# A change to a kernel

A Trainium2 kernel in raw Bass. Each change is traced through the code before it is run; then its result is given, and at the end why.

## The inputs

The reference program's inputs, by name, type and shape:

~~~text
x: float32 [16, 256, 512]
ctx_2048: float32 [16, 256, 512]
L0_xattn_ssm_kernel: float32 [32, 512]
L0_xattn_D: float32 [32]
L0_ffn_router_w: float32 [512, 8]
L0_ffn_Wa: float32 [8, 512, 128]
L0_ffn_Wb: float32 [8, 128, 512]
~~~

## The kernel

This version passes the check below. Parts that the changes do not touch are left out, as marked.

~~~python
from contextlib import ExitStack
import concourse.bass as bass
from concourse import mybir
F32 = mybir.dt.float32
F32R = mybir.dt.float32r
ALU = mybir.AluOpType
ACT = mybir.ActivationFunctionType
AX_X = mybir.AxisListType.X
P = 128
B = 16
HD = 8
H = 32
L = 512
NB = L // P
HALF = 2
BH = B // HALF
CH = HD * BH
REC = 36 * BH
D4 = 3 * CH
D0 = D4 + CH // 2
QREC = REC + 3 * BH
CREC = CH + 3 * BH
NREC = NB * HALF
G = 4
NG = H // G
HEADS = 2
E = 8
RANK = 128
# ... lines 29 to 31 left out
PARTS = [(0, 0), (0, 1), (1, 0)]
TH = HEADS * P
USES = E + HEADS
# ... lines 35 to 37 left out
def head(g, s):
    return g * G + s
def loads(g, s, ring):
    return g * (G // ring) + s // ring + 1
def before(g, s, n):
    return isinstance(g, int) and head(g, s) < n
def exists(g, s):
    return not isinstance(g, int) or 0 <= head(g, s) < H
def half_no(g, j):
    return HEADS * g + j
def half_exists(g, j):
    return not isinstance(g, int) or 0 <= half_no(g, j) < H // HEADS
def half_before(g, j, n):
    return isinstance(g, int) and half_no(g, j) < n
def tile(j, i):
    return (HEADS * j + i) % G
def expert_steps(g, s, r):
    j, p = s // HEADS, s % HEADS * NB + r
# ... lines 56 to 80 stand in the diff
        toep = [sb(f"toep{k}", [P, 2, L], F32R) for k in range(2)]
        csum4 = sb("csum4", [P, NREC, CH // 2])
        csum2 = sb("csum2", [P, NREC, CH // 4])
# ... lines 84 to 92 stand in the diff
        w = sb("w", [P, NREC, REC])
        att = sb("att", [P, NREC, CH])
        kp = w[0:H].rearrange("p n c -> p (n c)")[:, 0:PAD]
# ... lines 96 to 110 stand in the diff
        red = sb("red", [P, 6, HEADS])
        ex = sb("ex", [P, HEADS, E])
# ... lines 113 to 137 stand in the diff
        s_x2, s_mo2, s_dev2, s_ve2 = sem("x2_ready"), sem("mean_steps2"), sem("deviations2"), sem("var_eps2")
        s_rs2, s_nn0, s_nn, s_rl = sem("rstd2_ready"), sem("length_part"), sem("squared_length"), sem("rlength_ready")
        s_res, s_xn, s_xT, s_xev = sem("residual_kept"), sem("xn_ready"), sem("xn_transposed"), sem("xn_high")
# ... lines 141 to 149 stand in the diff
            group(1)
            with eng.Fori(2, NG - 1) as g:
                group(g)
            group(NG - 1)
            group(NG)
        @block.sync
# ... lines 156 to 166 stand in the diff
                if not before(g, s, 2):
                    sp.wait_ge(s_y, NB * (head(g, s) - 1))
                for k in range(2):
                    sp.dma_start(toep[k][:, s % 2, :].bitcast(F32), bass.AP(padded[k].tensor, head(g, s) * PAD + 1, [[1, P], [1, L]]))\
                        .then_inc(s_t[s % 2], 16)
            load_x(0, 0)
            sp.dma_start(cst[:], consts).then_inc(s_const, 16)
            load_c(0, 0)
            sp.dma_start(kp[:, P:PAD], taps).then_inc(s_taps, 16)
            sp.dma_start(skips[:], skip).then_inc(s_taps, 16)
            load_x(0, 1)
            load_c(0, 1)
# ... lines 179 to 198 stand in the diff
                    if exists(g, s + 1):
                        load_toeplitz(g, s + 1)
                    if exists(g, s + 2):
# ... lines 202 to 211 stand in the diff
                k = tile(j, i)
                sp.wait_ge(s_eu, USES * half_no(g, j) + E + i + 1)
                sp.dma_start(out_t[head(g, HEADS * j + i)], res[:, k, :]).then_inc(s_out[k], 16)
            run(sp, group)
            store(NG, -1, 1)
            for i in range(G):
                sp.wait_ge(s_out[i], 16 * NG)
        @block.gpsimd
# ... lines 220 to 231 stand in the diff
                pool.wait_ge(s_cs, 3 * h + 2)
# ... lines 233 to 240 stand in the diff
                for d in (1, 2, 3):
                    nc.gpsimd.tensor_tensor(q[:, :, (d - 1) * CH:d * CH], q[:, :, D0:D0 + CH],
                                            q[:, :, D0 + d * BH:D0 + d * BH + CH], ALU.add).then_inc(s_qs, 1)
                nc.gpsimd.tensor_tensor(q[:, :, D4:D0], q[:, :, D0:D0 + 32], q[:, :, D0 + 32:D0 + 64], ALU.add)\
                    .then_inc(s_qs, 1)
            def lengths(g, s):
# ... lines 247 to 260 stand in the diff
            def group(g):
                for s in range(G):
                    if exists(g, s + 1):
                        prep(g, s + 1)
                    if exists(g, s - 1):
# ... lines 266 to 271 stand in the diff
            def q_out(g, s):
                h = head(g, s)
                act.wait_ge(s_qT, h + 1)
                if not before(g, s, 2):
                    act.wait_ge(s_wt, NB * (h - 1))
                src = t_ps[:].rearrange("p (n c) -> p n c", n=NREC)
                nc.scalar.copy(qs[:, s % 2, :, D0:D0 + CH], src).then_inc(s_qev, 1)
                nc.scalar.copy(qs[:, s % 2, :, REC:QREC], src[:, :, 0:3 * BH]).then_inc(s_qev, 1)
            def moments(row, h, k, total, nmean, dev, steps, done):
                nc.scalar.activation(junk[:], row, ACT.Copy, accum_out=total[:, k:k + 1]).then_inc(steps, 1)
                act.wait_ge(steps, 2 * h + 1)
                nc.scalar.mul(nmean[:, k:k + 1], total[:, k:k + 1], -1.0 / L).then_inc(steps, 1)
                act.wait_ge(steps, 2 * h + 2)
                nc.scalar.activation(junk[:], row, ACT.Square, bias=nmean[:, k:k + 1], accum_out=dev[:, k:k + 1])\
                    .then_inc(done, 1)
            def moments1(g, s):
                h, k = head(g, s), s % 2
                act.wait_ge(s_x[s % G], 16 * loads(g, s, G))
                if not before(g, s, 2):
                    act.wait_ge(s_qn, h - 1)
                if not before(g, s, 3):
                    act.wait_ge(s_dev2, h - 2)
                elif h:
                    act.wait_ge(s_dev1, h)
                moments(x_in[:, s % G, :], h, k, total1, nmean1, dev1, s_mo1, s_dev1)
            def moments2(g, s):
# ... lines 298 to 320 stand in the diff
                    act.wait_ge(s_e, USES * (half_no(g, j) - 2) + E)
                nc.scalar.copy(xn_t[0][:, j % 2, :, i * P:(i + 1) * P], m_ps[:].rearrange("p (c t) -> p c t", c=NB))\
                    .then_inc(s_xev, 1)
            def exponentials(g, j):
                act.wait_ge(s_rt, ROUTE * half_no(g, j) + 3)
                nc.scalar.activation(ex[:], lg[:, 1], ACT.Exp).then_inc(s_ex, 1)
# ... lines 327 to 333 stand in the diff
            def copy_weights(g, j, e):
                u = half_no(g, j)
                act.wait_ge(s_e, USES * u + e + 1)
# ... lines 337 to 342 stand in the diff
            def back(step, g, s, *n):
                if half_exists(g, s // HEADS - 2):
                    step(g, s // HEADS - 2, *n)
            def even_head(g, s):
                if exists(g, s + 1):
                    moments1(g, s + 1)
# ... lines 349 to 371 stand in the diff
                front(exponentials, g, s)
                if exists(g, s + 1):
                    split_pairs(g, s + 1)
                    q_out(g, s + 1)
                front(combine_high, g, s)
# ... lines 377 to 390 stand in the diff
        @block.tensor
        def _(pe):
            def transpose_blocks(out, block_of, done):
                for n in range(NB):
                    turned = pe.matmul(out[:, n * P:(n + 1) * P], block_of(n), ident, start=(n == 0),
                                       stop=(n == NB - 1), is_transpose=True, skip_group_check=True)
                turned.then_inc(done, 1)
            def turn_q(g, s):
                h = head(g, s)
                pe.wait_ge(s_qn, h + 1)
                if not before(g, s, 2):
                    pe.wait_ge(s_x2, h - 1)
                transpose_blocks(t_ps, lambda n: qn[:, n * P:(n + 1) * P], s_qT)
            def convolve(g, s, r):
                h = head(g, s)
                if r == 0:
                    pe.wait_ge(s_t[s % 2], 32 * loads(g, s, 2))
                    pe.wait_ge(s_pair, h + 1)
                if not (before(g, s, 1) and r < 2):
                    pe.wait_ge(s_wt, NB * h + r - 1)
                for f in range(HALF):
                    for n in range(r + 1):
                        for a, b in PARTS:
                            product = pe.matmul(y_ps[r % 2][f][:, 0:REC], toep[a][:, s % 2, (r - n) * P:(r - n + 1) * P],
                                                pair[b][:, s % 2, n * HALF + f, :], start=(n == 0 and (a, b) == PARTS[0]),
                                                stop=(n == r and (a, b) == PARTS[-1]))
                product.then_inc(s_y, 1)
            def turn_attention(g, s):
                h = head(g, s)
                pe.wait_ge(s_sum, SUMS * (h + 1))
                pe.wait_ge(s_qev, 2 * min(h + 2, H) if isinstance(g, int) else 2 * (h + 2))
                transpose_blocks(t_ps, lambda n: att[:, n * HALF:(n + 1) * HALF, :], s_att)
            def turn_x(g, j, i):
                n = half_no(g, j) * HEADS + i
                pe.wait_ge(s_xn, n + 1)
                if i > 0:
# ... lines 427 to 437 stand in the diff
                            product = pe.matmul(m_ps[:, i * E:(i + 1) * E], xn_t[a][:, j % 2, n, i * P:(i + 1) * P],
                                                wr[b][:, n, :], start=(i == 0 and n == 0 and (a, b) == PARTS[0]),
                                                stop=(i == HEADS - 1 and n == NB - 1 and (a, b) == PARTS[-1]),
                                                skip_group_check=True)
                product.then_inc(s_lg, 1)
            def turn_combine(u):
                pe.wait_ge(s_rt, ROUTE * (u + 1))
                for i in range(HEADS):
                    turned = pe.matmul(m_ps[0:E, i * P:(i + 1) * P], comb[:, i, :], ident, start=(i == 0),
                                       stop=(i == HEADS - 1), is_transpose=True, skip_group_check=True)
                turned.then_inc(s_cT, 1)
            def expert_bank(g, j, use):
                if use >= 2 or not half_before(g, j, 1):
                    pe.wait_ge(s_eu, USES * half_no(g, j) + use - 1)
            def hidden(g, j, e):
# ... lines 453 to 462 stand in the diff
                                            stop=(c == NB - 1 and (a, b) == PARTS[-1]), skip_group_check=True)
                product.then_inc(s_e, 1)
# ... lines 465 to 477 stand in the diff
                for what, j, n in expert_steps(g, s, r):
                    if what == "T":
                        turn_x(g, j, n)
                    if what == "L":
                        logits(g, j)
                    if what == "R":
                        turn_combine(half_no(g, j))
                    if what == "S":
                        hidden(g, j, n)
                    if what == "O":
                        outputs(g, j, *n)
            def group(g):
                for s in range(G):
                    for r in range(NB):
                        if exists(g, s):
                            convolve(g, s, r)
                        if r == 1 and exists(g, s - 1):
                            turn_attention(g, s - 1)
                        if r == 2 and exists(g, s + 1):
                            turn_q(g, s + 1)
                        experts(g, s, r)
            pe.wait_ge(s_const, 16)
            turn_q(0, 0)
            run(pe, group)
        @block.vector
        def _(dve):
# ... lines 504 to 542 stand in the diff
                if r == 0:
                    dve.wait_ge(s_qs, NB * (h + 1))
                    if not before(g, s, 1):
                        dve.wait_ge(s_sum, SUMS * h)
                for f in range(HALF):
                    n = r * HALF + f
                    weighted = nc.vector.tensor_tensor(w[:, n, :], y_ps[r % 2][f][:, 0:REC], qs[:, s % 2, n, 0:REC], ALU.mult)
                weighted.then_inc(s_wt, 1)
            def sum_pairs(g, s, part):
                h = head(g, s)
                a = w[:, :, D0:REC]
                a2 = a.rearrange("p n (t c) -> p n t c", t=2)
                first = SUMS * h
                def add(out, in0, in1, after):
                    if after:
                        dve.wait_ge(s_sum, first + after)
                    nc.vector.tensor_tensor(out, in0, in1, ALU.add).then_inc(s_sum, 1)
# ... lines 560 to 583 stand in the diff
                dve.wait_ge(s_rs2, h + 1)
                nc.vector.scalar_tensor_tensor(nn[:, i:i + 1], rstd2[:, i:i + 1], rstd2[:, i:i + 1], dev2[:, i:i + 1],
# ... lines 586 to 598 stand in the diff
                nc.vector.tensor_tensor(xn_t[1][:, j % 2, :, cols], m_ps[:].rearrange("p (c t) -> p c t", c=NB),
                                        xn_t[0][:, j % 2, :, cols].bitcast(F32), ALU.subtract).then_inc(s_xlo, 1)
            def scale_logits(g, j):
                u, k = half_no(g, j), tile(j, 0)
                dve.wait_ge(s_lg, u + 1)
                dve.wait_ge(s_rl, HEADS * (u + 1))
                nc.vector.tensor_tensor(lg[:, 0], m_ps[:, 0:HEADS * E].rearrange("p (i e) -> p i e", i=HEADS),
                                        rlen[:, k:k + HEADS].unsqueeze(2).to_broadcast([P, HEADS, E]), ALU.mult)\
                    .then_inc(s_rt, 1)
            def route(g, j):
# ... lines 609 to 611 left out
                done = [1]
                wide = lambda a: a.unsqueeze(2).to_broadcast([P, HEADS, E])
                lower = preference.unsqueeze(1).to_broadcast([P, HEADS, E])
                def step(ins):
                    done[0] += 1
                    ins.then_inc(s_rt, 1)
                    dve.wait_ge(s_rt, first + done[0])
# ... lines 619 to 630 left out
                step(nc.vector.tensor_tensor(lg[:, 0], lg[:, 3], lg[:, 4], ALU.add))
                dve.wait_ge(s_ex, u + 1)
                step(nc.vector.tensor_tensor(lg[:, 5], ex[:], lg[:, 0], ALU.mult))
                step(nc.vector.reduce_sum(red[:, 4], lg[:, 5], AX_X))
                step(nc.vector.reciprocal(red[:, 5], red[:, 4]))
                step(nc.vector.tensor_tensor(comb[:], lg[:, 5], wide(red[:, 5]), ALU.mult))
            def combine_low(g, j):
                u = half_no(g, j)
                dve.wait_ge(s_cH, u + 1)
                nc.vector.tensor_tensor(comb_t[32:32 + E, :], m_ps[0:E, 0:TH], comb_t[0:E, :].bitcast(F32), ALU.subtract)\
# ... lines 641 to 647 stand in the diff
                dve.wait_ge(s_e, USES * half_no(g, j) + E + i + 1)
                dve.wait_ge(s_res, head(g, HEADS * j + i) + 1)
                nc.vector.tensor_tensor(res[:, k, :], e_ps[i][:], res[:, k, :], ALU.add).then_inc(s_eu, 1)
            nc.vector.memset(kp[:, 0:P], 0.0)
            dve.wait_ge(s_taps, 32)
            nc.vector.tensor_tensor(kp[:, P:P + 1], kp[:, P:P + 1], skips[:], ALU.add).then_inc(s_padd, 1)
            dve.wait_ge(s_padd, 1)
            nc.vector.tensor_copy(kpp[0], kp).then_inc(s_padd, 1)
# ... lines 656 to 665 stand in the diff
            def back(step, g, s, *n):
                if half_exists(g, s // HEADS - 2):
                    step(g, s // HEADS - 2, *n)
            def even_head(g, s):
                this, following, preceding = exists(g, s), exists(g, s + 1), exists(g, s - 1)
                if following:
                    var_eps(head(g, s + 1), (s + 1) % 2, dev1, ve1, s_dev1, s_ve1)
                if preceding:
                    sum_pairs(g, s - 1, 2)
                if this:
                    weigh(g, s, 0)
# ... lines 677 to 704 stand in the diff
                back(weigh_hidden, g, s, 6)
                if this:
                    sum_pairs(g, s, 1)
                back(weigh_hidden, g, s, 7)
                front(xn_low, g, s, 1)
            def odd_head(g, s):
                this, following, preceding = exists(g, s), exists(g, s + 1), exists(g, s - 1)
                if following:
# ... lines 713 to 729 stand in the diff
                if this:
                    weigh(g, s, 2)
                back(finish, g, s, 0)
                if following:
                    split_pairs(g, s + 1)
                front(combine_low, g, s)
# ... lines 736 to 738 left out
                    sum_pairs(g, s, 1)
                back(finish, g, s, 1)
# ... lines 741 to 755 stand in the diff
    import concourse.bacc as bacc
    from concourse.bass_utils import run_bass_kernel_spmd
    x_t = np.asarray(x).reshape(HALF, BH, H, HD, L).transpose(2, 0, 3, 1, 4).reshape(H, P, L)
    c = np.asarray(ctx_2048).reshape(HALF, BH, H, HD, NB, P)[..., ::-1].transpose(2, 5, 4, 0, 3, 1)
# ... lines 760 to 766 stand in the diff
           "w_r": np.asarray(L0_ffn_router_w), "w_a": np.asarray(L0_ffn_Wa), "w_b": np.asarray(L0_ffn_Wb),
           "consts": consts, "select": select}
    nc = bacc.Bacc("TRN2", target_bir_lowering=False, num_devices=1)
    arrays, args = {}, []
    for name, a in ins.items():
        a = np.ascontiguousarray(a)
        arrays[f"in_{name}_dram"] = a
        args.append(nc.dram_tensor(f"in_{name}_dram", a.shape, mybir.dt.from_np(a.dtype), kind="ExternalInput").ap())
    args.append(nc.dram_tensor("out_dram", [H, P, L], F32, kind="ExternalOutput").ap())
# ... lines 776 to 779 left out
~~~

## The check

Each version is built for the chip and then run in the instruction-level simulator with its race detector on. The run must end, and the outputs must be finite and agree with the reference within bounds. A version can fail by a data race, a semaphore race, a deadlock, NaN or inf, wrong values, a read of memory that it has not written, or a refusal by the build. The simulator fills memory that was never written with NaN and refuses most reads of bytes that still belong to an earlier tile.

## Change 1, to the kernel above

~~~diff
--- before.py
+++ after.py
@@ -56,25 +56,29 @@
     back = [(what, j - 2, n) for what, n in BACK[p]] if half_exists(g, j - 2) else []
     front = [(what, j - 1, n) for what, n in FRONT[p]] if half_exists(g, j - 1) else []
     return back + front
-SUMS = 10
+SUMS = 9
 ROUTE = 17
 def build(nc, x_t, c_t, taps, skip, w_r, w_a, w_b, consts, select, out_t):
     padded = [nc.dram_tensor(f"padded_taps_{part}", [H, PAD], F32, kind="Internal").ap() for part in ("high", "low")]
     with ExitStack() as ctx:
         def sb(name, shape, dt=F32):
             return ctx.enter_context(nc.sbuf_tensor(name, shape, dt))
+        def parts(name, shape):
+            high = sb(name + "_high", shape, F32R)
+            place = nc.sbuf_base
+            low = sb(name + "_low", shape, F32R)
+            return (high, low), nc.alloc_sbuf_tensor_at(name, shape, F32, offset=place)
         def sem(name):
             return ctx.enter_context(nc.semaphore(name))
         def bank(name):
             return ctx.enter_context(nc.psum_tensor(name, [P, 512], F32))
         cst = sb("cst", [P, P + E])
         ident, preference = cst[:, 0:P], cst[:, P:P + E]
-        sel = sb("sel", [40, E, P], F32R)
+        ones_f, ones = sb("ones_f", [40, E]), sb("ones", [40, E], F32R)
         minus_half = sb("minus_half", [P, G])
-        wa = [sb(f"wa{k}", [P, NB, E, RANK], F32R) for k in range(2)]
-        wb = sb("wb", [P, E, L])
-        wr_f = sb("wr_f", [P, NB, E])
-        wr = [sb(f"wr{k}", [P, NB, E], F32R) for k in range(2)]
+        wa, wa_f = parts("wa", [P, NB, E, RANK])
+        wb, wb_f = parts("wb", [P, E, L])
+        wr, wr_f = parts("wr", [P, NB, E])
         skips = sb("skips", [H, 1])
         x_in = sb("x_in", [P, G, L])
         c_in = sb("c_in", [P, 2, NREC, CREC])
@@ -84,9 +88,7 @@
         half = sb("half", [P, NREC, BH])
         csum1 = sb("csum1", [P, NREC, BH])
         csum = sb("csum", [P, NREC, BH])
-        cdiff = sb("cdiff", [P, NREC, CH])
-        prod = sb("prod", [P, NREC, REC])
-        pair = [sb(f"pair{k}", [P, 2, NREC, REC], F32R) for k in range(2)]
+        pair, prod = parts("pair", [P, 2, NREC, REC])
         kpp = [pair[k][0:H, 1].rearrange("p n c -> p (n c)")[:, 0:PAD] for k in range(2)]
         qn = sb("qn", [P, L])
         qs = sb("qs", [P, 2, NREC, QREC])
@@ -96,15 +98,14 @@
         junk = sb("junk", [P, L])
         total1, nmean1, dev1 = sb("total1", [P, 2]), sb("nmean1", [P, 2]), sb("dev1", [P, 2])
         ve1 = sb("ve1", [P, 2])
-        rstd1 = sb("rstd1", [P, 2])
-        x2 = sb("x2", [P, G, L])
+        rstd1, shift1 = sb("rstd1", [P, 2]), sb("shift1", [P, 2])
         total2, nmean2, dev2 = sb("total2", [P, G]), sb("nmean2", [P, G]), sb("dev2", [P, G])
         ve2 = sb("ve2", [P, G])
-        rstd2 = sb("rstd2", [P, G])
+        rstd2, shift2 = sb("rstd2", [P, G]), sb("shift2", [P, G])
         nn = sb("nn", [P, G])
         nn2 = sb("nn2", [P, G])
         rlen = sb("rlen", [P, G])
-        xn = sb("xn", [P, 2, L])
+        xn = sb("xn", [P, L])
         xn_t = [sb(f"xn_t{k}", [P, 2, NB, TH], F32R) for k in range(2)]
         res = sb("res", [P, G, L])
         lg = sb("lg", [P, 6, HEADS, E])
@@ -113,25 +114,25 @@
         comb = sb("comb", [P, HEADS, E])
         comb_t = sb("comb_t", [40, TH], F32R)
         cw = sb("cw", [P, 2, TH])
-        hs = sb("hs", [P, E, TH])
-        wa_f = hs[:].rearrange("p e t -> p (e t)")
-        sel_f = res[0:40].rearrange("p i l -> p (i l)")[:, 0:E * P]
+        hs, hw = parts("hidden", [P, E, TH])
         y_ps = [[bank(f"y{i}{f}") for f in range(HALF)] for i in range(2)]
         t_ps = bank("t_ps")
         m_ps = bank("m_ps")
         e_ps = [bank("e0"), bank("e1")]
-        s_const, s_w, s_taps = sem("const_loaded"), sem("weights_loaded"), sem("taps_loaded")
+        s_const, s_taps = sem("const_loaded"), sem("taps_loaded")
         s_pad0, s_padd, s_padw = sem("pad_zeroed"), sem("padded_steps"), sem("padded_written")
-        s_stage, s_wah, s_wal = sem("weights_staged"), sem("weights_high"), sem("weights_low")
-        s_wrh, s_wrl = sem("router_high"), sem("router_low")
-        s_wb = sem("output_weights_loaded")
+        s_high, s_low = sem("weights_high"), sem("weights_low")
+        s_load = [sem(f"weights_loaded{k}") for k in range(NB + 3)]
+        s_ones, s_sel = sem("ones_loaded"), sem("ones_rounded")
         s_x = [sem(f"x_loaded{i}") for i in range(G)]
         s_c = [sem(f"c_loaded{i}") for i in range(2)]
         s_t = [sem(f"toep_loaded{i}") for i in range(2)]
-        s_sel, s_selr, s_half = sem("comb_rows_zeroed"), sem("select_rounded"), sem("minus_half_ready")
+        s_zero, s_half = sem("comb_rows_zeroed"), sem("halves_ready")
         s_mo1, s_dev1, s_ve1, s_rstd1 = sem("mean_steps1"), sem("deviations1"), sem("var_eps1"), sem("rstd1_ready")
         s_cs, s_csum, s_cd, s_pair = sem("channel_sum_steps"), sem("channel_sum"), sem("channel_diff"), sem("pairs_ready")
         s_prod, s_ph = sem("products"), sem("pairs_high")
+        s_sh1, s_sh2 = sem("shift1_ready"), sem("shift2_ready")
+        s_d23 = sem("part_sums")
         s_qn, s_qT, s_qev, s_qs = sem("q_normed"), sem("q_transposed"), sem("q_evacuated"), sem("q_sums")
         s_y, s_wt = sem("conv_done"), sem("weighted")
         s_sum, s_att = sem("sum_steps"), sem("att_transposed")
@@ -141,9 +142,12 @@
         s_xlo = sem("xn_low")
         s_lg, s_rt, s_ex = sem("logits"), sem("routing_steps"), sem("exp_done")
         s_cT, s_cH, s_cL = sem("combine_transposed"), sem("combine_high"), sem("combine_low")
-        s_cc = sem("combine_copied")
+        s_cc, s_hh, s_hl = sem("combine_copied"), sem("hidden_high"), sem("hidden_low")
         s_e, s_eu = sem("expert_done"), sem("expert_used")
         s_out = [sem(f"stored{i}") for i in range(G)]
+        weights = [[k[:] for k in (*wr, wr_f)]] + [[k[:, c] for k in (*wa, wa_f)] for c in range(NB)]
+        weights += [[k[:, n:n + E // 2] for k in (*wb, wb_f)] for n in (0, E // 2)]
+        WEIGHTS = [(0, 1), (2, 3), (4,), (5, 6)]
         block = ctx.enter_context(nc.Block())
         def run(eng, group):
             group(0)
@@ -156,11 +160,12 @@
         def _(sp):
             def load_x(g, s):
                 if not before(g, s, G):
-                    sp.wait_ge(s_x2, head(g, s - G) + 1)
+                    sp.wait_ge(s_res, head(g, s) - G + 1)
+                    sp.wait_ge(s_xn, head(g, s) - G + 1)
                 sp.dma_start(x_in[:, s % G, :], x_t[head(g, s)]).then_inc(s_x[s % G], 16)
             def load_c(g, s):
                 if not before(g, s, 2):
-                    sp.wait_ge(s_prod, 2 * (head(g, s) - 1))
+                    sp.wait_ge(s_prod, head(g, s) - 1)
                 sp.dma_start(c_in[:, s % 2], c_t[head(g, s)].rearrange("p (n c) -> p n c", n=NREC))\
                     .then_inc(s_c[s % 2], 16)
             def load_toeplitz(g, s):
@@ -179,20 +184,17 @@
             sp.wait_ge(s_padd, 3)
             for k in range(2):
                 sp.dma_start(padded[k], kpp[k].bitcast(F32)).then_inc(s_padw, 16)
-            load_x(0, 2)
-            sp.dma_start(sel_f, select).then_inc(s_w, 16)
-            sp.dma_start(wr_f[:], w_r.rearrange("(c p) e -> p c e", p=P)).then_inc(s_w, 16)
+            sp.dma_start(ones_f[:], select).then_inc(s_ones, 16)
+            sp.dma_start(wr_f[:], w_r.rearrange("(c p) e -> p c e", p=P)).then_inc(s_load[0], 16)
             sp.wait_ge(s_padw, 32)
             load_toeplitz(0, 0)
-            def stage(k):
-                if k:
-                    sp.wait_ge(s_wal, k)
-                for n in range(2):
-                    sp.dma_start(wa_f[:, n * E * RANK:(n + 1) * E * RANK].rearrange("p (e n) -> p e n", e=E),
-                                 w_a[:, (2 * k + n) * P:(2 * k + n + 1) * P, :].rearrange("e p n -> p e n"))\
-                        .then_inc(s_stage, 16)
-            stage(0)
-            sp.dma_start(wb[:], w_b.rearrange("e p n -> p e n")).then_inc(s_wb, 16)
+            for c in range(NB):
+                sp.dma_start(wa_f[:, c], w_a[:, c * P:(c + 1) * P, :].rearrange("e p n -> p e n"))\
+                    .then_inc(s_load[1 + c], 16)
+            for n in range(2):
+                part = slice(n * E // 2, (n + 1) * E // 2)
+                sp.dma_start(wb_f[:, part], w_b[part].rearrange("e p n -> p e n"))\
+                    .then_inc(s_load[1 + NB + n], 16)
             def group(g):
                 for s in range(G):
                     j = s // HEADS
@@ -202,10 +204,8 @@
                         load_c(g, s + 2)
                     if s % HEADS == 0 and half_exists(g, j - 3):
                         store(g, j - 3, 1)
-                    if exists(g, s + 3):
-                        load_x(g, s + 3)
-                    if before(g, s, 2) and s == 1:
-                        stage(1)
+                    if exists(g, s + 2):
+                        load_x(g, s + 2)
                     if s % HEADS == 1 and half_exists(g, j - 2):
                         store(g, j - 2, 0)
             def store(g, j, i):
@@ -220,12 +220,14 @@
         def _(pool):
             def power(out, base, done):
                 nc.gpsimd.tensor_tensor(out, base, minus_half[:, 0:1], ALU.pow).then_inc(done, 1)
+            def shift(out, nmean, rstd, done):
+                nc.gpsimd.tensor_tensor(out, nmean, rstd, ALU.mult).then_inc(done, 1)
             def prep(g, s):
-                h = head(g, s)
-                pool.wait_ge(s_c[s % 2], 16 * loads(g, s, 2))
+                h, k = head(g, s), s % 2
+                pool.wait_ge(s_c[k], 16 * loads(g, s, 2))
                 if not before(g, s, 1):
                     pool.wait_ge(s_cd, h)
-                c = c_in[:, s % 2]
+                c = c_in[:, k]
                 nc.gpsimd.tensor_tensor(csum4[:], c[:, :, 0:32], c[:, :, 32:64], ALU.add).then_inc(s_cs, 1)
                 pool.wait_ge(s_cs, 3 * h + 1)
                 nc.gpsimd.tensor_tensor(csum2[:], csum4[:, :, 0:16], csum4[:, :, 16:32], ALU.add).then_inc(s_cs, 1)
@@ -233,8 +235,19 @@
                 nc.gpsimd.tensor_tensor(csum1[:], csum2[:, :, 0:8], csum2[:, :, 8:16], ALU.add).then_inc(s_cs, 1)
                 pool.wait_ge(s_cs, 3 * h + 3)
                 nc.gpsimd.tensor_tensor(csum[:], csum1[:], half[:], ALU.mult).then_inc(s_csum, 1)
+                pool.wait_ge(s_csum, h + 1)
+                if not before(g, s, 2):
+                    pool.wait_ge(s_y, NB * (h - 1))
+                elif s == 1:
+                    pool.wait_ge(s_padw, 32)
+                nc.gpsimd.tensor_tensor(
+                    prod[:, k, :, D0:REC].rearrange("p n (k b) -> p n k b", b=BH),
+                    c[:, :, 0:CH].rearrange("p n (k b) -> p n k b", b=BH),
+                    csum[:].unsqueeze(2).to_broadcast([P, NREC, HD, BH]), ALU.subtract).then_inc(s_cd, 1)
                 pool.wait_ge(s_ve1, h + 1)
-                power(rstd1[:, s % 2:s % 2 + 1], ve1[:, s % 2:s % 2 + 1], s_rstd1)
+                power(rstd1[:, k:k + 1], ve1[:, k:k + 1], s_rstd1)
+                pool.wait_ge(s_rstd1, h + 1)
+                shift(shift1[:, k:k + 1], nmean1[:, k:k + 1], rstd1[:, k:k + 1], s_sh1)
             def q_sums(g, s):
                 pool.wait_ge(s_qev, 2 * head(g, s) + 2)
                 q = qs[:, s % 2]
@@ -247,14 +260,22 @@
                 h, i = head(g, s), s % G
                 pool.wait_ge(s_ve2, h + 1)
                 power(rstd2[:, i:i + 1], ve2[:, i:i + 1], s_rs2)
+                pool.wait_ge(s_rs2, h + 1)
+                shift(shift2[:, i:i + 1], nmean2[:, i:i + 1], rstd2[:, i:i + 1], s_sh2)
                 pool.wait_ge(s_nn, h + 1)
                 j = s // HEADS
                 if not half_before(g, j, 2):
                     pool.wait_ge(s_rt, ROUTE * (half_no(g, j) - 2) + 1)
                 power(rlen[:, i:i + 1], nn2[:, i:i + 1], s_rl)
+            def part_sums(g, s):
+                h = head(g, s)
+                pool.wait_ge(s_wt, NB * (h + 1))
+                if not before(g, s, 1):
+                    pool.wait_ge(s_att, h)
+                nc.gpsimd.tensor_tensor(att[:], w[:, :, CH:2 * CH], w[:, :, 2 * CH:D4], ALU.add).then_inc(s_d23, 1)
             nc.gpsimd.memset(minus_half[:], -0.5).then_inc(s_half, 1)
             nc.gpsimd.memset(half[:], 0.5).then_inc(s_half, 1)
-            nc.gpsimd.memset(comb_t[:].bitcast(F32), 0.0).then_inc(s_sel, 1)
+            nc.gpsimd.memset(comb_t[:].bitcast(F32), 0.0).then_inc(s_zero, 1)
             pool.wait_ge(s_half, 2)
             prep(0, 0)
             q_sums(0, 0)
@@ -266,6 +287,8 @@
                         lengths(g, s - 1)
                     if exists(g, s + 1):
                         q_sums(g, s + 1)
+                    if exists(g, s):
+                        part_sums(g, s)
             run(pool, group)
         @block.scalar
         def _(act):
@@ -298,23 +321,31 @@
                 h, i = head(g, s), s % G
                 act.wait_ge(s_x2, h + 1)
                 act.wait_ge(s_dev1, min(h + 3, H) if isinstance(g, int) else h + 3)
-                moments(x2[:, i, :], h, i, total2, nmean2, dev2, s_mo2, s_dev2)
+                moments(x_in[:, i, :], h, i, total2, nmean2, dev2, s_mo2, s_dev2)
             def split_pairs(g, s):
                 h, k = head(g, s), s % 2
-                act.wait_ge(s_prod, 2 * (h + 1))
-                if not before(g, s, 2):
-                    act.wait_ge(s_y, NB * (h - 1))
-                elif s == 1:
-                    act.wait_ge(s_padw, 32)
-                nc.scalar.copy(pair[0][:, k], prod[:]).then_inc(s_ph, 1)
+                act.wait_ge(s_prod, h + 1)
+                nc.scalar.copy(pair[0][:, k], prod[:, k]).then_inc(s_ph, 1)
+            def norm(out, row, rstd, shift, done):
+                nc.scalar.activation(out, row, ACT.Identity, bias=shift, scale=rstd).then_inc(done, 1)
+            def norm_q(g, s):
+                h, k = head(g, s), s % 2
+                act.wait_ge(s_sh1, h + 1)
+                if not before(g, s, 1):
+                    act.wait_ge(s_qT, h)
+                norm(qn[:], x_in[:, s % G, :], rstd1[:, k:k + 1], shift1[:, k:k + 1], s_qn)
+            def norm_x(g, j, i):
+                k, n = tile(j, i), half_no(g, j) * HEADS + i
+                act.wait_ge(s_sh2, n + 1)
+                if not (half_before(g, j, 1) and i == 0):
+                    act.wait_ge(s_xT, n)
+                norm(xn[:], x_in[:, k, :], rstd2[:, k:k + 1], shift2[:, k:k + 1], s_xn)
             def keep(g, j, i):
                 k, n = tile(j, i), head(g, HEADS * j + i)
                 act.wait_ge(s_x2, n + 1)
-                if half_before(g, j, 2):
-                    act.wait_ge(s_selr, 1)
-                else:
+                if not half_before(g, j, 2):
                     act.wait_ge(s_out[k], 16 * (g + j // 2))
-                nc.scalar.copy(res[:, k, :], x2[:, k, :]).then_inc(s_res, 1)
+                nc.scalar.copy(res[:, k, :], x_in[:, k, :]).then_inc(s_res, 1)
             def xn_out(g, j, i):
                 act.wait_ge(s_xT, half_no(g, j) * HEADS + i + 1)
                 if not half_before(g, j, 2):
@@ -327,7 +358,7 @@
             def combine_high(g, j):
                 act.wait_ge(s_cT, half_no(g, j) + 1)
                 if half_before(g, j, 1):
-                    act.wait_ge(s_sel, 1)
+                    act.wait_ge(s_zero, 1)
                 else:
                     act.wait_ge(s_e, USES * (half_no(g, j) - 1) + E)
                 nc.scalar.copy(comb_t[0:E, :], m_ps[0:E, 0:TH]).then_inc(s_cH, 1)
@@ -337,6 +368,9 @@
                 if e >= 2:
                     act.wait_ge(s_eu, USES * u + e - 1)
                 nc.scalar.copy(cw[:, e % 2, :], e_ps[e % 2][:, TH:2 * TH]).then_inc(s_cc, 1)
+            def hidden_high(g, j, e):
+                act.wait_ge(s_eu, USES * half_no(g, j) + e + 2)
+                nc.scalar.copy(hs[0][:, e:e + 2, :], hw[:, e:e + 2, :]).then_inc(s_hh, 1)
             def front(step, g, s, *n):
                 if half_exists(g, s // HEADS - 1):
                     step(g, s // HEADS - 1, *n)
@@ -349,23 +383,32 @@
                 back(copy_weights, g, s, 0)
                 back(copy_weights, g, s, 1)
                 front(keep, g, s, 0)
+                if exists(g, s + 1):
+                    norm_q(g, s + 1)
                 if exists(g, s - 1):
                     moments2(g, s - 1)
+                back(hidden_high, g, s, 0)
                 back(copy_weights, g, s, 2)
                 back(copy_weights, g, s, 3)
+                front(norm_x, g, s, 0)
                 if exists(g, s + 1):
                     q_out(g, s + 1)
+                back(hidden_high, g, s, 2)
                 back(copy_weights, g, s, 4)
                 if exists(g, s + 1):
                     split_pairs(g, s + 1)
                 back(copy_weights, g, s, 5)
                 front(xn_out, g, s, 0)
+                front(norm_x, g, s, 1)
+                back(hidden_high, g, s, 4)
                 back(copy_weights, g, s, 6)
                 back(copy_weights, g, s, 7)
                 front(xn_out, g, s, 1)
             def odd_head(g, s):
+                back(hidden_high, g, s, 6)
                 if exists(g, s + 1):
                     moments1(g, s + 1)
+                    norm_q(g, s + 1)
                 if exists(g, s - 1):
                     moments2(g, s - 1)
                 front(keep, g, s, 1)
@@ -377,14 +420,14 @@
             def group(g):
                 for s in range(G):
                     (odd_head if s % HEADS else even_head)(g, s)
-                    if before(g, s, 2):
-                        act.wait_ge(s_stage, 32 * (s + 1))
-                        nc.scalar.copy(wa[0][:, 2 * s:2 * s + 2].rearrange("p n e r -> p (n e r)"), wa_f).then_inc(s_wah, 1)
-                    if before(g, s, 2) and s == 1:
-                        act.wait_ge(s_w, 32)
-                        nc.scalar.copy(sel[:].rearrange("p e m -> p (e m)"), sel_f).then_inc(s_selr, 1)
-                        nc.scalar.copy(wr[0][:], wr_f[:]).then_inc(s_wrh, 1)
+                    if before(g, s, 1):
+                        act.wait_ge(s_ones, 16)
+                        nc.scalar.copy(ones[:], ones_f[:]).then_inc(s_sel, 1)
+                    for k in WEIGHTS[s] if before(g, s, G) else ():
+                        act.wait_ge(s_load[k], 16)
+                        nc.scalar.copy(weights[k][0], weights[k][2]).then_inc(s_high, 1)
             moments1(0, 0)
+            norm_q(0, 0)
             split_pairs(0, 0)
             q_out(0, 0)
             run(act, group)
@@ -427,11 +470,11 @@
                     pe.wait_ge(s_xlo, n)
                 elif not half_before(g, j, 1):
                     pe.wait_ge(s_cL, half_no(g, j))
-                transpose_blocks(m_ps, lambda b: xn[:, i, b * P:(b + 1) * P], s_xT)
+                transpose_blocks(m_ps, lambda b: xn[:, b * P:(b + 1) * P], s_xT)
             def logits(g, j):
                 pe.wait_ge(s_xlo, HEADS * (half_no(g, j) + 1))
                 if half_before(g, j, 1):
-                    pe.wait_ge(s_wrl, 1)
+                    pe.wait_ge(s_low, 1)
                 for i in range(HEADS):
                     for n in range(NB):
                         for a, b in PARTS:
@@ -453,10 +496,10 @@
                 if e == 0:
                     pe.wait_ge(s_cL, half_no(g, j) + 1)
                     if half_before(g, j, 1):
-                        pe.wait_ge(s_selr, 1)
-                        pe.wait_ge(s_wal, 2)
+                        pe.wait_ge(s_sel, 1)
+                        pe.wait_ge(s_low, len(weights))
                 expert_bank(g, j, e)
-                pe.matmul(e_ps[e % 2][:, TH:2 * TH], sel[:, e, :], comb_t[:], start=True, stop=False, skip_group_check=True)
+                pe.matmul(e_ps[e % 2][:, TH:2 * TH], ones[:, e:e + 1].to_broadcast([40, P]), comb_t[:], start=True, stop=False, skip_group_check=True)
                 for c in range(NB):
                     for a, b in PARTS:
                         product = pe.matmul(e_ps[e % 2][:, 0:TH], wa[a][:, c, e, :], xn_t[b][:, j % 2, c, :], start=False,
@@ -465,13 +508,13 @@
             def outputs(g, j, i, part):
                 if part == 0:
                     expert_bank(g, j, E + i)
-                    if half_before(g, j, 1) and i == 0:
-                        pe.wait_ge(s_wb, 16)
-                elif i == 0:
-                    pe.wait_ge(s_eu, USES * half_no(g, j) + E)
-                for e in range(part * E // 2, (part + 1) * E // 2):
-                    product = pe.matmul(e_ps[i][:], hs[:, e, i * P:(i + 1) * P], wb[:, e, :],
-                                        start=(e == 0), stop=(e == E - 1))
+                if i == 0:
+                    pe.wait_ge(s_hl, E // 2 * half_no(g, j) + E // 4 * (part + 1))
+                experts = range(part * E // 2, (part + 1) * E // 2)
+                for e in experts:
+                    for a, b in PARTS:
+                        product = pe.matmul(e_ps[i][:], hs[a][:, e, i * P:(i + 1) * P], wb[b][:, e, :],
+                                            start=(e == 0 and (a, b) == PARTS[0]), stop=(e == E - 1 and (a, b) == PARTS[-1]))
                 if part == 1:
                     product.then_inc(s_e, 1)
             def experts(g, s, r):
@@ -504,39 +547,29 @@
             def var_eps(h, k, dev, ve, s_dev, s_ve):
                 dve.wait_ge(s_dev, h + 1)
                 nc.vector.tensor_scalar(ve[:, k:k + 1], dev[:, k:k + 1], 1.0 / L, EPS, ALU.mult, ALU.add).then_inc(s_ve, 1)
-            def norm_q(g, s):
-                h, k = head(g, s), s % 2
-                dve.wait_ge(s_rstd1, h + 1)
-                if not before(g, s, 1):
-                    dve.wait_ge(s_qT, h)
-                nc.vector.tensor_scalar(qn[:], x_in[:, s % G, :], nmean1[:, k:k + 1], rstd1[:, k:k + 1],
-                                        ALU.add, ALU.mult).then_inc(s_qn, 1)
-            def products_by_one(g, s):
+            def products_1(g, s):
+                if before(g, s, 2) and s == 1:
+                    dve.wait_ge(s_padw, 32)
+                dve.wait_ge(s_c[s % 2], 16 * loads(g, s, 2))
+                product(s, 1)
+                product(s, 2)
+            def product(s, d):
+                c = c_in[:, s % 2]
+                nc.vector.tensor_tensor(prod[:, s % 2, :, (d - 1) * CH:d * CH], c[:, :, 0:CH],
+                                        c[:, :, d * BH:d * BH + CH], ALU.mult)
+            def products_2(g, s):
                 h = head(g, s)
-                c = c_in[:, s % 2]
-                dve.wait_ge(s_csum, h + 1)
-                if not before(g, s, 1):
-                    dve.wait_ge(s_pair, h)
-                nc.vector.tensor_tensor(
-                    cdiff[:].rearrange("p n (k b) -> p n k b", b=BH), c[:, :, 0:CH].rearrange("p n (k b) -> p n k b", b=BH),
-                    csum[:].unsqueeze(2).to_broadcast([P, NREC, HD, BH]), ALU.subtract).then_inc(s_cd, 1)
-                product(c, 1)
-            def product(c, d):
-                return nc.vector.tensor_tensor(prod[:, :, (d - 1) * CH:d * CH], c[:, :, 0:CH],
-                                               c[:, :, d * BH:d * BH + CH], ALU.mult)
-            def products(g, s):
-                h = head(g, s)
-                c = c_in[:, s % 2]
-                product(c, 2)
-                product(c, 3)
-                nc.vector.tensor_tensor(prod[:, :, D4:D0], c[:, :, 0:32], c[:, :, 32:64], ALU.mult).then_inc(s_prod, 1)
+                c, p = c_in[:, s % 2], prod[:, s % 2]
+                product(s, 3)
+                nc.vector.tensor_tensor(p[:, :, D4:D0], c[:, :, 0:32], c[:, :, 32:64], ALU.mult)
                 dve.wait_ge(s_cd, h + 1)
-                nc.vector.scalar_tensor_tensor(prod[:, :, D0:REC], cdiff[:], 2.0, c[:, :, 0:CH], ALU.mult, ALU.mult)\
+                nc.vector.scalar_tensor_tensor(p[:, :, D0:REC], p[:, :, D0:REC], 2.0, c[:, :, 0:CH], ALU.mult, ALU.mult)\
                     .then_inc(s_prod, 1)
             def split_pairs(g, s):
                 h, k = head(g, s), s % 2
                 dve.wait_ge(s_ph, h + 1)
-                nc.vector.tensor_tensor(pair[1][:, k], prod[:], pair[0][:, k].bitcast(F32), ALU.subtract).then_inc(s_pair, 1)
+                nc.vector.tensor_tensor(pair[1][:, k], prod[:, k], pair[0][:, k].bitcast(F32), ALU.subtract)\
+                    .then_inc(s_pair, 1)
             def weigh(g, s, r):
                 h = head(g, s)
                 dve.wait_ge(s_y, NB * h + r + 1)
@@ -560,24 +593,19 @@
                 if part == 0:
                     dve.wait_ge(s_wt, NB * (h + 1))
                     add(a, a, w[:, :, 0:CH], 0)
-                    if not before(g, s, 1):
-                        dve.wait_ge(s_att, h)
-                    add(att[:], w[:, :, CH:2 * CH], w[:, :, 2 * CH:D4], 0)
+                    add(a2, a2, w[:, :, D4:D0].unsqueeze(2).to_broadcast([P, NREC, 2, CH // 2]), 1)
                 if part == 1:
-                    add(a2, a2, w[:, :, D4:D0].unsqueeze(2).to_broadcast([P, NREC, 2, CH // 2]), 1)
-                    add(a, a, att[:], 3)
+                    dve.wait_ge(s_d23, h + 1)
+                    add(a, a, att[:], 2)
                 for d in {0: (), 1: (1,), 2: (2, 3)}[part]:
-                    k, lo, after = d * BH, (d - 1) * CH, 2 * d + 2
+                    k, lo, after = d * BH, (d - 1) * CH, 2 * d + 1
                     out = att[:] if d == 3 else a
                     add(out[:, :, k:CH], a[:, :, k:CH], w[:, :, lo:lo + CH - k], after)
                     add(out[:, :, 0:k], a[:, :, 0:k], w[:, :, lo + CH - k:lo + CH], after)
             def residual(g, s):
                 h, i = head(g, s), s % G
                 dve.wait_ge(s_att, h + 1)
-                if not before(g, s, G):
-                    dve.wait_ge(s_res, h - G + 1)
-                nc.vector.tensor_tensor(x2[:, i, :], t_ps[:], x_in[:, i, :], ALU.add).then_inc(s_x2, 1)
-                dve.wait_ge(s_x2, h + 1)
+                nc.vector.tensor_tensor(x_in[:, i, :], t_ps[:], x_in[:, i, :], ALU.add).then_inc(s_x2, 1)
             def lengths(g, s):
                 h, i = head(g, s), s % G
                 var_eps(h, i, dev2, ve2, s_dev2, s_ve2)
@@ -586,13 +614,6 @@
                                                ALU.mult, ALU.mult).then_inc(s_nn0, 1)
                 dve.wait_ge(s_nn0, h + 1)
                 nc.vector.tensor_scalar(nn2[:, i:i + 1], nn[:, i:i + 1], 1e-24, None, ALU.max).then_inc(s_nn, 1)
-            def norm_x(g, j, i):
-                k, n = tile(j, i), head(g, HEADS * j + i)
-                dve.wait_ge(s_rs2, n + 1)
-                if not half_before(g, j, 1):
-                    dve.wait_ge(s_xT, n - 1)
-                nc.vector.tensor_scalar(xn[:, i, :], x2[:, k, :], nmean2[:, k:k + 1], rstd2[:, k:k + 1],
-                                        ALU.add, ALU.mult).then_inc(s_xn, 1)
             def xn_low(g, j, i):
                 dve.wait_ge(s_xev, HEADS * half_no(g, j) + i + 1)
                 cols = slice(i * P, (i + 1) * P)
@@ -641,7 +662,7 @@
                     .then_inc(s_cL, 1)
             def weigh_hidden(g, j, e):
                 dve.wait_ge(s_cc, E * half_no(g, j) + e + 1)
-                nc.vector.tensor_tensor(hs[:, e, :], e_ps[e % 2][:, 0:TH], cw[:, e % 2, :], ALU.mult)\
+                nc.vector.tensor_tensor(hw[:, e, :], e_ps[e % 2][:, 0:TH], cw[:, e % 2, :], ALU.mult)\
                     .then_inc(s_eu, 1)
             def finish(g, j, i):
                 k = tile(j, i)
@@ -656,10 +677,13 @@
             dve.wait_ge(s_padd, 2)
             nc.vector.tensor_tensor(kpp[1], kp, kpp[0].bitcast(F32), ALU.subtract).then_inc(s_padd, 1)
             var_eps(0, 0, dev1, ve1, s_dev1, s_ve1)
-            norm_q(0, 0)
-            products_by_one(0, 0)
-            products(0, 0)
+            products_1(0, 0)
+            products_2(0, 0)
             split_pairs(0, 0)
+            def hidden_low(g, j, e):
+                dve.wait_ge(s_hh, E // 2 * half_no(g, j) + e // 2 + 1)
+                nc.vector.tensor_tensor(hs[1][:, e:e + 2, :], hw[:, e:e + 2, :],
+                                        hs[0][:, e:e + 2, :].bitcast(F32), ALU.subtract).then_inc(s_hl, 1)
             def front(step, g, s, *n):
                 if half_exists(g, s // HEADS - 1):
                     step(g, s // HEADS - 1, *n)
@@ -677,28 +701,27 @@
                 back(weigh_hidden, g, s, 0)
                 back(weigh_hidden, g, s, 1)
                 if following:
-                    norm_q(g, s + 1)
+                    products_1(g, s + 1)
                 if preceding:
                     residual(g, s - 1)
-                if following:
-                    products_by_one(g, s + 1)
+                back(hidden_low, g, s, 0)
                 back(weigh_hidden, g, s, 2)
                 if this:
                     weigh(g, s, 1)
                 back(weigh_hidden, g, s, 3)
                 if following:
-                    products(g, s + 1)
+                    products_2(g, s + 1)
                 if preceding:
                     lengths(g, s - 1)
-                front(norm_x, g, s, 0)
                 if this:
                     weigh(g, s, 2)
+                back(hidden_low, g, s, 2)
                 back(weigh_hidden, g, s, 4)
-                front(norm_x, g, s, 1)
                 if following:
                     split_pairs(g, s + 1)
                 back(weigh_hidden, g, s, 5)
                 front(xn_low, g, s, 0)
+                back(hidden_low, g, s, 4)
                 if this:
                     weigh(g, s, 3)
                     sum_pairs(g, s, 0)
@@ -713,17 +736,17 @@
                     var_eps(head(g, s + 1), (s + 1) % 2, dev1, ve1, s_dev1, s_ve1)
                 if preceding:
                     sum_pairs(g, s - 1, 2)
+                back(hidden_low, g, s, 6)
                 if this:
                     weigh(g, s, 0)
                 if following:
-                    norm_q(g, s + 1)
-                    products_by_one(g, s + 1)
+                    products_1(g, s + 1)
                 if preceding:
                     residual(g, s - 1)
                 if this:
                     weigh(g, s, 1)
                 if following:
-                    products(g, s + 1)
+                    products_2(g, s + 1)
                 if preceding:
                     lengths(g, s - 1)
                 front(route, g, s)
@@ -741,15 +764,10 @@
             def group(g):
                 for s in range(G):
                     (odd_head if s % HEADS else even_head)(g, s)
-                    if before(g, s, 3) and s in (1, 2):
-                        dve.wait_ge(s_wah, s)
-                        part = slice(2 * s - 2, 2 * s)
-                        nc.vector.tensor_tensor(wa[1][:, part].rearrange("p n e r -> p (n e r)"), wa_f,
-                                                wa[0][:, part].rearrange("p n e r -> p (n e r)").bitcast(F32),
-                                                ALU.subtract).then_inc(s_wal, 1)
-                    if before(g, s, 2) and s == 1:
-                        dve.wait_ge(s_wrh, 1)
-                        nc.vector.tensor_tensor(wr[1][:], wr_f[:], wr[0][:].bitcast(F32), ALU.subtract).then_inc(s_wrl, 1)
+                    for k in WEIGHTS[s] if before(g, s, G) else ():
+                        dve.wait_ge(s_high, k + 1)
+                        high, low, whole = weights[k]
+                        nc.vector.tensor_tensor(low, whole, high.bitcast(F32), ALU.subtract).then_inc(s_low, 1)
             run(dve, group)
 def kernel(x, ctx_2048, L0_xattn_ssm_kernel, L0_xattn_D, L0_ffn_router_w, L0_ffn_Wa, L0_ffn_Wb):
     import numpy as np
@@ -760,7 +778,7 @@
     c_t = np.concatenate([c, c[:, :, :, :, 0:3]], axis=4).reshape(H, P, NREC * CREC)
     consts = np.concatenate([np.eye(P, dtype=np.float32),
                              np.tile(np.arange(E, 0, -1, dtype=np.float32), (P, 1))], axis=1)
-    select = np.zeros((40, E, P), np.float32)
+    select = np.zeros((40, E), np.float32)
     for e in range(E):
         select[e, e] = select[32 + e, e] = 1.0
     ins = {"x_t": x_t, "c_t": c_t, "taps": np.asarray(L0_xattn_ssm_kernel), "skip": np.asarray(L0_xattn_D).reshape(H, 1),
~~~

### Trace

1. Hunks in order.
 - SUMS 10→9; `parts` allocates high, low and an F32 alias at `nc.sbuf_base`; `sel` becomes `ones`; wa, wb, wr, pair/prod and hidden use `parts`; cdiff and x2 go; xn shrinks to [P, L]; shift1, shift2 appear.
 - Semaphores: s_load[7], s_high, s_low, s_ones, s_zero, s_sh1, s_sh2, s_d23, s_hh, s_hl; s_prod counts 1 per head.
 - sync: load_x waits s_res and s_xn and runs at s+2; load_c waits head-1; weights load straight into aliases.
 - gpsimd: channel difference into prod, shifts, part_sums into att.
 - scalar: norm_q, norm_x, hidden_high, weight rounding.
 - tensor: xn index, broadcast stationary, three-part outputs, s_hl.
 - vector: products split, sums renumbered, residual in place, hidden_low, weight lows.

2. Space and aliases. Bytes per partition: wb +16384, hidden +8192; removed sel 4096, x2 8192, xn 2048, cdiff 2048, prod 9216. Net is about -1 KiB. `place` is read after the high part is allocated; each high size (128, 16384, 18432, 8192 bytes) is a multiple of 32, so the base after it stays aligned and is low's start. The in-place subtraction then has identical input and output addresses.

3. Does an old reader still hold prod slot k when it is written? Slot k is also pair low, read by `convolve` of head h-2. Pool waits `s_y, NB * (h - 1)`. The vector queue has no such wait in `products_1`, but it follows `weigh(g, s, 0)`, which waits s_y ≥ NB*s+1; the new head is s+1, whose need is NB*s. Example: head 6, weigh(5,0) waits 21, need 20. Closed. Head 1: kpp occupies slot 1, and both engines wait s_padw 32. Head 0 uses slot 0, untouched by kpp.

4. Scalar `split_pairs` lost its s_y wait. It waits s_prod h+1, issued after the vector's s_y wait, so pair high is covered transitively; s_padw likewise. The vector's in-place low waits s_ph. The unsignalled products precede the signalled one in the vector's FIFO queue. `scalar_tensor_tensor` reads Pool's difference after s_cd h+1.

5. c_in: load_c for head 2 waits s_prod 1. Pool's last read of the slot incremented s_cd, which that product waited on. Both readers wait s_c. csum is produced and read by Pool with s_csum h+1 between; the next csum4 waits s_cd h.

6. Sum numbering. Part 0: adds 1, 2 (after 1). Part 1: add 3 (after 2, with s_d23), d=1 adds 4, 5 (after 3). Part 2: d=2 adds 6, 7 (after 5), d=3 adds 8, 9 (after 7). Total 9, equal to SUMS; turn_attention waits 9(h+1). Is att overwritten early by Pool? part_sums waits s_wt and s_att h, so the previous transpose has read att. w is rewritten by head h+1 after s_sum, beyond s_d23. No gap.

7. x_in lifetime. residual overwrites x_in after s_att, which follows weighting, q and norm_q. moments2, keep and norm_x read it after s_x2. The reload of head 4 waits s_res 1 and s_xn 1; norm_x follows moments2 on the scalar queue through s_sh2. Is there a cycle? At s=4, load_x(6) waits keep and norm_x of head 2, both in scalar group 4; x for head 5 was issued in group 3. At odd s=5, load_x(7) needs head 3: norm_x(1) in group 4 and keep(1) in group 5. No cycle.

8. Shift scalars. rstd1 and shift1 of slot k are rewritten only after moments1 of h+2, which waits s_qn h+1; norm_q read them before that. For the G-wide second set, reuse is four heads later, after norm_x. The value x*rstd + nmean*rstd equals the old (x+nmean)*rstd.

9. xn single buffer: norm_x waits s_xT ≥ n, turn_x waits s_xn n+1. i=1 runs on scalar after `xn_out` 0. It needs Pool lengths(s-1), fed by the vector's lengths(s-1), ahead of weigh(s,2). The passing turn_x 1 already needed xn_low 0, behind weigh_hidden 5, so the added copy_weights 5 dependency precedes it anyway.

10. hidden chain. hidden_high(e) waits s_eu e+2 (weigh_hidden e+1); hidden_low waits s_hh. Even head: weigh_hidden 0, 1, then residual, hidden_low 0. Scalar runs copies 0, 1, norm_q, moments2 (needs that residual), hidden_high 0. Ordered. hidden_low 2 follows scalar q_out, needing turn_q after convolve(s,2), which needs only weigh(s,0). hidden_low 4 needs norm_x 1, fed earlier. hidden_low 6 is in the odd head and scalar starts that head with hidden_high 6. Four s_hl per half; outputs wait 4u+2 then 4u+4. hw reuse follows `finish`, which waits both output products. The BACK and FRONT tables are left out, so whether a part-1 output sits before turn_x 1 cannot be read; the odd-head finish placement does not suggest it.

11. Pool order in group s: prep(s+1), lengths(s-1), q_sums(s+1), part_sums(s). prep's s_y NB*s needs head s-1's convolution, independent of group s scalar work. q_sums needs q_out(s+1), which scalar issues before combine_high in odd heads. The vector's sum_pairs part 1 comes late. At g=NG, s=0, lengths(31) still runs and residual(31) has its transpose.

12. Weights. Seven entries; scalar at s=0..3 copies 0-1, 2-3, 4, 5-6; s_high k+1 matches. Each load has its own semaphore. logits waits s_low 1, first hidden (g=1, s=0) waits 7, which also covers wb. keep lost s_selr, rightly, since res no longer stages sel.

13. `ones[:, e:e+1].to_broadcast([40, P])` is a stationary operand of step 0, fp32r. The Trainium skill's TensorE page allows column steps from -1,023 to 1,024 for fast load, which includes 0. Rows e and 32+e hold 1, the same matrix as before. s_sel guards it and ones_f is loaded under s_ones.

14. Weighing: no fault is established. The riskiest new access is the vector's write into prod slot k over pair low, closed by `weigh(g, s, 0)` waiting `s_y` before `products_1`. Residual doubt rests on the unseen step tables and the alias allocator. The forecast is a pass.

Verdict before the run: it passes the check (chance of passing: 77 in 100).

### Result

The version passed the check.

## Why change 1 passed

A near version failed with a semaphore race:

~~~text
SemaphoreRace: Activation (I-994) waits for semaphore $105 weights_staged >= 32, which can be met by SP (I-72) (incremented it to 32) and also by SP (I-77) (incremented it to 112): on hardware the wait may pass after either.
~~~

From that version to this one:

~~~diff
--- before.py
+++ after.py
@@ -122,5 +122,6 @@
         s_const, s_taps = sem("const_loaded"), sem("taps_loaded")
         s_pad0, s_padd, s_padw = sem("pad_zeroed"), sem("padded_steps"), sem("padded_written")
-        s_stage, s_high, s_low = sem("weights_staged"), sem("weights_high"), sem("weights_low")
+        s_high, s_low = sem("weights_high"), sem("weights_low")
+        s_load = [sem(f"weights_loaded{k}") for k in range(NB + 3)]
         s_ones, s_sel = sem("ones_loaded"), sem("ones_rounded")
         s_x = [sem(f"x_loaded{i}") for i in range(G)]
@@ -185,12 +186,14 @@
                 sp.dma_start(padded[k], kpp[k].bitcast(F32)).then_inc(s_padw, 16)
             sp.dma_start(ones_f[:], select).then_inc(s_ones, 16)
-            sp.dma_start(wr_f[:], w_r.rearrange("(c p) e -> p c e", p=P)).then_inc(s_stage, 16)
+            sp.dma_start(wr_f[:], w_r.rearrange("(c p) e -> p c e", p=P)).then_inc(s_load[0], 16)
             sp.wait_ge(s_padw, 32)
             load_toeplitz(0, 0)
             for c in range(NB):
-                sp.dma_start(wa_f[:, c], w_a[:, c * P:(c + 1) * P, :].rearrange("e p n -> p e n")).then_inc(s_stage, 16)
+                sp.dma_start(wa_f[:, c], w_a[:, c * P:(c + 1) * P, :].rearrange("e p n -> p e n"))\
+                    .then_inc(s_load[1 + c], 16)
             for n in range(2):
                 part = slice(n * E // 2, (n + 1) * E // 2)
-                sp.dma_start(wb_f[:, part], w_b[part].rearrange("e p n -> p e n")).then_inc(s_stage, 16)
+                sp.dma_start(wb_f[:, part], w_b[part].rearrange("e p n -> p e n"))\
+                    .then_inc(s_load[1 + NB + n], 16)
             def group(g):
                 for s in range(G):
@@ -422,5 +425,5 @@
                         nc.scalar.copy(ones[:], ones_f[:]).then_inc(s_sel, 1)
                     for k in WEIGHTS[s] if before(g, s, G) else ():
-                        act.wait_ge(s_stage, 16 * (k + 1))
+                        act.wait_ge(s_load[k], 16)
                         nc.scalar.copy(weights[k][0], weights[k][2]).then_inc(s_high, 1)
             moments1(0, 0)
~~~

The place that could most easily have broken is the weight staging. Seven DMAs, one for the router, four for `wa_f` and two for `wb_f`, are issued from sync with no wait between the `wa_f` and `wb_f` loads, so several are in flight together. Scalar rounds each as it lands.

The line that keeps this right is `act.wait_ge(s_load[k], 16)`: each load has its own semaphore with a single increment of 16, so only that load's completion can meet the wait.

The near version put all seven on `s_stage` and waited `16 * (k + 1)`. Its message says that `weights_staged >= 32` can be met by I-72 or by I-77, whose increment brings the count to 112. The count 112 is 7 × 16, the whole set; 32 is the wait for k = 1. I-72 and I-77 are likely the first `wa_f` load and the last `wb_f` load. A later load could then stand in for the awaited one, and scalar would round a block that had not landed.

The rule comes from the message, and the Trainium skill's DMA page agrees: a wait that counts only some of the DMAs in flight needs a semaphore that the others do not increment, unless their increments are ordered after the wait or after the increments it counts, because early engine completions of a later DMA can fill the count.

The trace in hindsight. The forecast was right. Step 12 decided it: "Each load has its own semaphore" is the property the near version lacked, though the step did not say why sharing would fail, and step 14 named the prod slot as riskiest instead.

Step 9 is true in "already needed xn_low 0, behind weigh_hidden 5, so the added copy_weights 5 dependency precedes it anyway", but it names only one of the new scalar dependencies: `norm_x` 1 now also follows `hidden_high` 2, which needs `weigh_hidden` 3; that too precedes `weigh_hidden` 5, so the conclusion stands.

Step 10 rested on the left-out BACK and FRONT tables, and step 2 on the alias allocator. The pass settles both doubts for the simulator; a chip run is not run.

To carry over. When staged copies through a reused buffer are replaced by several DMAs in flight at once, check that no consumer's wait is on a count that another DMA also raises, unless the wait counts that DMA's increment or the increment is ordered after the wait or after the increments it counts.
